# A change to a kernel

A Trainium2 kernel in Tile for eight cores. Each change is traced through the code before it is run; then its result is given, and at the end why.

## The inputs

From the reference program:

~~~python
kernel_name = 'mk_perceiver_d1_seqx_r4_56fbec'
~~~

The reference program's inputs, by name, type and shape, before any split over the cores:

~~~text
x: bfloat16 [128, 32, 256]
ctx_1024: bfloat16 [128, 257, 256]
L0_xattn_Wq: bfloat16 [256, 256]
L0_xattn_bq: bfloat16 [256]
L0_xattn_Wk: bfloat16 [256, 256]
L0_xattn_bk: bfloat16 [256]
L0_xattn_Wv: bfloat16 [256, 256]
L0_xattn_bv: bfloat16 [256]
L0_xattn_Wo: bfloat16 [256, 256]
L0_xattn_bo: bfloat16 [256]
L0_attn_in_w: bfloat16 [512, 256]
L0_attn_in_b: bfloat16 [512]
L0_attn_conv_w: bfloat16 [512, 1, 3]
L0_attn_conv_b: bfloat16 [512]
L0_attn_x_proj_w: bfloat16 [80, 512]
L0_attn_x_proj_b: bfloat16 [80]
L0_attn_dt_w: bfloat16 [512, 64]
L0_attn_dt_b: bfloat16 [512]
L0_attn_A_log: bfloat16 [512, 16]
L0_attn_D_param: bfloat16 [512]
L0_attn_out_w: bfloat16 [256, 512]
L0_attn_out_b: bfloat16 [256]
L0_ffn_w_gate: bfloat16 [1024, 256]
L0_ffn_w_up: bfloat16 [1024, 256]
L0_ffn_w_down: bfloat16 [256, 1024]
~~~

## The kernel

This version passes the check below.

~~~python
import concourse.bass as bass
from concourse import mybir
_BF = mybir.dt.bfloat16
_F16 = mybir.dt.float16
_F32 = mybir.dt.float32
_A = mybir.AluOpType
_F = mybir.ActivationFunctionType
_X = mybir.AxisListType.X
def input_shard_spec():
    ax = ("core_a", "core_b", "hbm")
    return {"x": (ax, None, None), "ctx_1024": (ax, None, None)}
def kernel(tc, ins, outs):
    nc = tc.nc
    x, ctx, out = ins["x"], ins["ctx_1024"], outs[0]
    V, S, G, T, D = nc.vector, nc.scalar, nc.gpsimd, nc.tensor, nc.sync
    NB, L, C = 16, 32, 256
    NT = 4
    with (
        tc.sbuf_pool(name="cst", bufs=1) as cp,
        tc.sbuf_pool(name="wk", bufs=2) as wp,
        tc.psum_pool(name="ps", bufs=2) as pp,
        tc.tile_pool(name="dr", bufs=1, space=bass.MemoryType.DRAM) as dp,
    ):
        pA_cm = tc.sbuf_pool(name="pA", bufs=1)
        pA = pA_cm.__enter__()
        def sa(shape, dt, name):
            return pA.tile(shape, dt, name=name)
        def sb(shape, dt, name):
            return cp.tile(shape, dt, name=name)
        def pbank(name="mm", bufs=5):
            return pp.tile([128, 512], _F32, name=name, tag=name, bufs=bufs)
        def ptr(name="tp", dt=_BF, bufs=3):
            return pp.tile([128, 1024], dt, name=name, tag="tp", bufs=bufs)
        def ldw(eng, name, key, pat, shape, mk=sa, **kw):
            t = mk(shape, _BF, name)
            eng.dma_start(out=t[:], in_=ins[key].rearrange(pat, **kw))
            return t
        ms = tc.manual_schedule()
        ms.__enter__()
        x_sb = sa([128, NT, C], _BF, "x_sb")
        xna = sa([128, NT, C], _BF, "xna")
        xnv = x.rearrange("(g b) l c -> (b l) g c", b=4)
        for k in range(2):
            (S, D)[k].dma_start(out=xna[:, k * 2:k * 2 + 2, :], in_=xnv[:, k * 2:k * 2 + 2, :])
        ident = sb([128, 128], _BF, "ident")
        G.memset(ident[:], 1.0)
        G.affine_select(out=ident[:], in_=ident[:], pattern=[[-1, 128]], compare_op=_A.is_equal,
                        fill=0.0, base=0, channel_multiplier=1)
        half = sb([128, 4], _F32, "half")
        G.memset(half[:], -0.5)
        wq = ldw(S, "wq", "L0_xattn_Wq", "(k p) c -> p k c", [128, 2, C], p=128)
        wk = ldw(S, "wkk", "L0_xattn_Wk", "(k p) c -> p k c", [128, 2, C], p=128)
        ctx_sb = sa([128, NB, 2, C], _BF, "ctx_sb")
        for g in range(4):
            D.dma_start(out=ctx_sb[:, g * 4:(g + 1) * 4],
                        in_=ctx[g * 4:(g + 1) * 4, 0:256, :].rearrange("b (p j) c -> p b j c", j=2))
        ctl = sa([16, C], _BF, "ctl")
        sm = sb([128, 104], _BF, "sm")
        with nc.allow_non_contiguous_dma(reason="small bias columns"):
            G.dma_start(out=sm[:, 92:94], in_=ins["L0_xattn_bq"].rearrange("(k p) -> p k", p=128))
        G.dma_start(out=ctl[:], in_=ctx[:, 256, :])
        G.dma_start(out=sm[:, 0:64], in_=ins["L0_attn_A_log"].rearrange("(p k) n -> p (k n)", k=4))
        G.dma_start(out=sm[:, 64:76], in_=ins["L0_attn_conv_w"].rearrange("(p k) o w -> p (k o w)", k=4))
        xv = x.rearrange("b (t l) c -> l b t c", t=NT)
        for l in range(8):
            (S if l < 2 else D).dma_start(out=x_sb[l * 16:(l + 1) * 16, :, :], in_=xv[l])
        wo = ldw(D, "wo", "L0_xattn_Wo", "(k p) c -> p k c", [128, 2, C], p=128)
        wv = ldw(D, "wv", "L0_xattn_Wv", "(k p) c -> p k c", [128, 2, C], p=128)
        inw = ldw(D, "inw", "L0_attn_in_w", "(p k) c -> p k c", [128, 4, C], k=4)
        xpw = ldw(D, "xpw", "L0_attn_x_proj_w", "a b -> a b", [80, 512])
        dtw = ldw(D, "dtw", "L0_attn_dt_w", "(p k) c -> p k c", [128, 4, 64], k=4)
        outw = ldw(D, "outw", "L0_attn_out_w", "(k p) d -> p k d", [128, 2, 512], mk=sb, p=128)
        wg = ldw(D, "wg", "L0_ffn_w_gate", "(p k) c -> p k c", [128, 8, C], mk=sb, k=8)
        wu = ldw(D, "wu", "L0_ffn_w_up", "(p k) c -> p k c", [128, 8, C], mk=sb, k=8)
        wd = ldw(D, "wd", "L0_ffn_w_down", "(k p) i -> p k i", [128, 2, 1024], mk=sb, p=128)
        def ln_bn(src):
            st = wp.tile([128, 6], _F32, name="st", tag="st", bufs=4)
            V.bn_stats(st[:], src)
            return st
        def ln_stats(src, k, mvt):
            V.bn_aggr(mvt[:, k, :], ln_bn(src)[:])
        def ln_rstd(mvt, rs, a, b):
            V.tensor_scalar(rs[:, a:b], mvt[:, a:b, 1], 1e-5, None, _A.add)
            G.tensor_tensor(rs[:, a:b], rs[:, a:b], half[:, a:b], _A.pow)
        xnT = sa([128, 2, 512], _BF, "xnT")
        mva = sa([128, NT, 2], _F32, "mva")
        rsa = sa([128, NT], _F32, "rsa")
        ctl128 = sa([128, C], _BF, "ctl128")
        V.memset(ctl128[:], 0.0)
        sts = [ln_bn(xna[:, t, :]) for t in range(NT)]
        for t in range(NT):
            V.bn_aggr(mva[:, t, :], sts[t][:])
        ln_rstd(mva, rsa, 0, NT)
        q = G
        q.dma_start(out=sm[:, 76:80], in_=ins["L0_attn_in_b"].rearrange("(p k) -> p k", k=4))
        q.dma_start(out=sm[:, 80:84], in_=ins["L0_attn_conv_b"].rearrange("(p k) -> p k", k=4))
        q.dma_start(out=sm[:, 84:88], in_=ins["L0_attn_dt_b"].rearrange("(p k) -> p k", k=4))
        q.dma_start(out=sm[:, 88:92], in_=ins["L0_attn_D_param"].rearrange("(p k) -> p k", k=4))
        with nc.allow_non_contiguous_dma(reason="small bias columns"):
            q.dma_start(out=sm[:, 94:96], in_=ins["L0_xattn_bv"].rearrange("(k p) -> p k", p=128))
            q.dma_start(out=sm[0:80, 96:97], in_=ins["L0_attn_x_proj_b"].rearrange("(p o) -> p o", o=1))
        ctlb = sa([128, 4, C], _BF, "ctlb")
        for b in range(4):
            G.dma_start(out=ctlb[b * 32:(b + 1) * 32, :, :],
                        in_=ctx.rearrange("(g b) s c -> b s g c", b=4)[b, 256:257].broadcast_to([32, 4, C]))
        bob = sa([128, C], _BF, "bob")
        q.dma_start(out=bob[:], in_=ins["L0_xattn_bo"].rearrange("(o c) -> o c", o=1).broadcast_to([128, C]))
        oub = sb([128, C], _BF, "oub")
        q.dma_start(out=oub[:], in_=ins["L0_attn_out_b"].rearrange("(o c) -> o c", o=1).broadcast_to([128, C]))
        identh = sb([128, 128], _F16, "identh")
        G.tensor_copy(identh[:], ident[:])
        onesf = sb([128, 128], _F32, "onesf")
        G.memset(onesf[:], 1.0)
        hp = sa([128, 4, 34 * 16], _BF, "hp")
        for h in range(4):
            G.memset(hp[:, h, 0:16], 0.0)
            G.memset(hp[:, h, 33 * 16:34 * 16], 0.0)
        dtT = sb([80, 4, 128], _BF, "dtT")
        G.memset(dtT[:], 0.0)
        neg192 = sb([128, 1], _F32, "neg192")
        G.memset(neg192[:], -192.0)
        neg1536 = sb([128, 1], _F32, "neg1536")
        G.memset(neg1536[:], -1536.0)
        def w4(dst, pt):
            return dst
        m1 = sa([128, 2, C], _BF, "m1")
        ps = pbank()
        for k in range(2):
            for o in range(2):
                T.matmul(ps[:, k * 256:(k + 1) * 256], wq[:, o, k * 128:(k + 1) * 128], wk[:, o, :],
                         start=(o == 0), stop=(o == 1))
        S.activation(m1[:].rearrange("p k c -> p (k c)"), ps[:], _F.Copy, scale=1.0 / 16.0)
        ctT = sa([128, 2, NB, 258], _BF, "ctT")
        def ctx_tr(b2, eng):
            pt = ptr()
            ptv = pt[:].rearrange("p (k b j t) -> p k b j t", k=2, b=2, j=2)
            for k in range(2):
                for b in range(2):
                    for j in range(2):
                        T.transpose(ptv[:, k, b, j, :], ctx_sb[:, b2 * 2 + b, j, k * 128:(k + 1) * 128], ident[:])
            pt4 = pt[:].rearrange("p (k b s) -> p k b s", k=2, b=2)
            if eng is V:
                V.tensor_copy(ctT[:, :, b2 * 2:b2 * 2 + 2, 0:256], pt4)
            else:
                S.activation(ctT[:, :, b2 * 2:b2 * 2 + 2, 0:256], pt4, _F.Copy)
        ctx_tr(0, S)
        ctx_tr(1, S)
        pt = ptr()
        ptv = pt[:].rearrange("p (k t) -> p k t", k=2)
        for t in range(NT):
            xn = pA.tile([128, C], _BF, name="xn", tag="xn", bufs=4)
            V.tensor_scalar(xn[:], xna[:, t, :], mva[:, t, 0:1], rsa[:, t:t + 1], _A.subtract, _A.mult)
            for k in range(2):
                T.transpose(ptv[:, k, t * 128:(t + 1) * 128], xn[:, k * 128:(k + 1) * 128], ident[:])
        V.tensor_copy(xnT[:, 0, :], pt[:, 0:512])
        S.activation(xnT[:, 1, :], pt[:, 512:1024], _F.Copy)
        xnTl = sa([128, 2, 512], _BF, "xnTl")
        qb = sb([128, 2], _F32, "qb")
        ps = pbank()
        for k in range(2):
            for o in range(2):
                T.matmul(ps[:, k:k + 1], wk[:, o, k * 128:(k + 1) * 128], sm[:, 92 + o:93 + o],
                         start=(o == 0), stop=(o == 1))
        V.tensor_scalar(qb[:], ps[:, 0:2], 1.0 / 16.0, None, _A.mult)
        ctx_tr(2, V)
        qT = sa([128, 2, 512], _BF, "qT")
        for k in range(2):
            ps = pbank()
            for c in range(2):
                T.matmul(ps[:], m1[:, c, k * 128:(k + 1) * 128], xnT[:, c, :], start=(c == 0), stop=(c == 1))
            if k == 0:
                S.activation(qT[:, k, :], ps[:], _F.Identity, bias=qb[:, k:k + 1])
            else:
                V.tensor_scalar(qT[:, k, :], ps[:], qb[:, k:k + 1], None, _A.add)
        ctx_tr(3, S)
        V.tensor_copy(ctl128[0:16, :], ctl[:])
        pt = ptr()
        for k in range(2):
            T.transpose(pt[:, k * 128:(k + 1) * 128], ctl128[:, k * 128:(k + 1) * 128], ident[:])
        for k in range(2):
            V.tensor_copy(ctT[:, k, :, 256], pt[:, k * 128:k * 128 + 16])
        sf = sb([128, 104], _F32, "sf")
        V.tensor_copy(sf[:, 0:96], sm[:, 0:96])
        V.tensor_copy(sf[0:80, 96:97], sm[0:80, 96:97])
        negA = sb([128, 64], _F32, "negA")
        S.activation(negA[:], sf[:, 0:64], _F.Exp)
        G.tensor_scalar(negA[:], negA[:], -1.0, 0.0, _A.mult, _A.add)
        xb = sa([128, NT, C], _F32, "xb")
        for t in range(NT):
            G.tensor_tensor(xb[:, t, :], x_sb[:, t, :], bob[:], _A.add)
        diag = sb([128, 12, 128], _BF, "diag")
        diagA = sb([128, 64, 128], _BF, "diagA")
        attT = sa([128, 2, 512], _BF, "attT")
        P, sr, PT, at, lt = [], [], [], [], []
        for g in range(4):
            ps = pbank()
            for b in range(4):
                for k in range(2):
                    T.matmul(ps[b * 32:(b + 1) * 32, 0:257],
                             qT[:, k, (g * 4 + b) * 32:(g * 4 + b + 1) * 32],
                             ctT[:, k, g * 4 + b, 0:257], start=(k == 0), stop=(k == 1),
                             tile_position=(0, b * 32))
            if g < 2:
                ctx_tr(g * 2 + 4, V)
                ctx_tr(g * 2 + 5, S)
            nm = sa([128, 1], _F32, "nm%d" % g)
            V.tensor_reduce(nm[:], ps[:, 0:257], _X, _A.max, negate=True)
            P.append(sa([128, 258], _BF, "P%d" % g))
            sr.append(sa([128, 2], _F32, "sr%d" % g))
            S.activation(P[g][:, 0:257], ps[:, 0:257], _F.Exp, bias=nm[:], accum_out=sr[g][:, 0:1])
        woT = sa([128, 2, C], _BF, "woT")
        wovT = sa([128, 2, C], _BF, "wovT")
        bvb = sa([128, 2, 128], _BF, "bvb")
        def base(t):
            ps = pbank()
            tl = slice(t * 128, (t + 1) * 128)
            for k in range(2):
                T.matmul(ps[:, 0:256], bvb[:, k, :], woT[:, k, :], start=(k == 0), stop=False)
            for k in range(2):
                T.matmul(ps[:, 0:256], xnTl[:, k, tl], woT[:, k, :], start=False, stop=(k == 1))
            V.tensor_tensor(xb[:, t, :], ps[:, 0:256], xb[:, t, :], _A.add)
        def pt_stage(g):
            pt = ptr()
            for j in range(2):
                T.transpose(pt[:, j * 128:(j + 1) * 128], P[g][:, j * 128:(j + 1) * 128], ident[:])
            PT.append(pA.tile([128, 2, 128], _BF, name="PT", tag="PT", bufs=4))
            V.tensor_copy(PT[g][:].rearrange("p j t -> p (j t)"), pt[:, 0:256])
            V.tensor_copy(sr[g][:, 1:2], P[g][:, 256:257])
            V.reciprocal(sr[g][:, 0:1], sr[g][:, 0:1])
            V.tensor_tensor(sr[g][:, 1:2], sr[g][:, 1:2], sr[g][:, 0:1], _A.mult)
            lt.append(pA.tile([128, C], _BF, name="lt", tag="lt", bufs=4))
            G.tensor_scalar(lt[g][:], ctlb[:, g, :], sr[g][:, 1:2], 1.0, _A.mult, _A.mult)
        def av_stage(g):
            ps2 = pbank()
            for b in range(4):
                for j in range(2):
                    T.matmul(ps2[b * 32:(b + 1) * 32, 0:256], PT[g][:, j, b * 32:(b + 1) * 32],
                             ctx_sb[:, g * 4 + b, j, :], start=(j == 0), stop=(j == 1),
                             tile_position=(0, b * 32))
            at.append(pA.tile([128, C], _BF, name="at", tag="at", bufs=4))
            V.scalar_tensor_tensor(at[g][:], ps2[:, 0:256], sr[g][:, 0:1], lt[g][:], _A.mult, _A.add)
        def at_stage(g):
            pt = ptr()
            for k in range(2):
                T.transpose(pt[:, k * 128:(k + 1) * 128], at[g][:, k * 128:(k + 1) * 128], ident[:])
            S.activation(attT[:].rearrange("p k (l b) -> p k b l", b=16)[:, :, g * 4:(g + 1) * 4, :],
                         pt[:, 0:256].rearrange("p (k b l) -> p k b l", k=2, b=4), _F.Copy)
        asum = sb([128, 8], _F32, "asum")
        ws = sb([128, 8], _F32, "ws")
        wgT = sb([128, 2, 1024], _BF, "wgT")
        wuT = sb([128, 2, 1024], _BF, "wuT")
        wdT = sb([128, 8, C], _BF, "wdT")
        owT = sb([128, 4, C], _BF, "owT")
        def q_abs(i):
            jnk = wp.tile([128, 1024], _BF, name="jnk", tag="gs")
            wf = (wg, wu, wd)[i][:].rearrange("p k c -> p (k c)")
            for k in range(2):
                S.activation(jnk[:], wf[:, k * 1024:(k + 1) * 1024], _F.Abs, accum_out=asum[:, k * 3 + i:k * 3 + i + 1])
        def q_scale():
            ps = pbank()
            for k in range(2):
                T.matmul(ps[:, 0:3], onesf[:], asum[:, k * 3:k * 3 + 3], start=(k == 0), stop=(k == 1))
            V.tensor_scalar(ws[:, 0:3], ps[:, 0:3], 1.0 / 262144.0, 1e-5, _A.mult, _A.max)
            V.reciprocal(ws[:, 3:6], ws[:, 0:3])
            V.tensor_scalar(ws[:, 0:3], ws[:, 0:3], 1.0 / 127.0, None, _A.mult)
        def q_round(i, eng):
            tb = (wg, wu, wd)[i][:].rearrange("p k c -> p (k c)")
            eng.tensor_scalar(tb, tb, ws[:, 3 + i:4 + i], 192.0, _A.mult, _A.add)
            V.tensor_scalar(tb, tb, 193.0, 191.0, _A.min, _A.max)
        def q_tr(i, c, eng):
            tb = (wg, wu, wd)[i][:].rearrange("p k c -> p (k c)")
            pt = ptr()
            if i < 2:
                dst = (wgT, wuT)[i][:, c, :]
                for k in range(8):
                    T.transpose(pt[:, k * 128:(k + 1) * 128], tb[:, k * 256 + c * 128:k * 256 + (c + 1) * 128], ident[:])
            else:
                tbv = tb.rearrange("p (o i k) -> p o k i", o=2, k=8)
                dst = wdT[:, c * 4:(c + 1) * 4, :].rearrange("p k c -> p (k c)")
                for k in range(4):
                    for o in range(2):
                        T.transpose(pt[:, k * 256 + o * 128:k * 256 + (o + 1) * 128], tbv[:, o, c * 4 + k, :], ident[:])
            if eng is V:
                V.tensor_scalar(dst, pt[:], -192.0, None, _A.add)
            else:
                S.activation(dst, pt[:], _F.Identity, bias=neg192[:])
        def mkdiagA(a, b, eng):
            for k in range(a, b):
                if eng is S:
                    S.activation(diagA[:, k, :], ident[:], _F.Copy, scale=negA[:, k:k + 1])
                else:
                    eng.tensor_scalar(diagA[:, k, :], ident[:], negA[:, k:k + 1], 1.0, _A.mult, _A.mult)
        pt = ptr()
        for m in range(2):
            for o in range(2):
                T.transpose(pt[:, m * 256 + o * 128:m * 256 + (o + 1) * 128], wo[:, o, m * 128:(m + 1) * 128], ident[:])
        S.activation(woT[:].rearrange("p k c -> p (k c)"), pt[:, 0:512], _F.Copy)
        for m in range(2):
            V.tensor_copy(bvb[:, m, :], sm[:, 94 + m:95 + m].broadcast_to([128, 128]))
        ps = pbank()
        for c in range(2):
            for m in range(2):
                T.matmul(ps[:, c * 256:(c + 1) * 256], wv[:, m, c * 128:(c + 1) * 128], woT[:, m, :],
                         start=(m == 0), stop=(m == 1))
        S.activation(wovT[:].rearrange("p k c -> p (k c)"), ps[:], _F.Copy)
        G.tensor_copy(xnTl[:, 0, :].rearrange("p (l b) -> p b l", b=16), xnT[:, 0, :].rearrange("p (b l) -> p b l", b=16))
        G.tensor_copy(xnTl[:, 1, :].rearrange("p (l b) -> p b l", b=16), xnT[:, 1, :].rearrange("p (b l) -> p b l", b=16))
        q_abs(0)
        pt_stage(0)
        pt_stage(1)
        pt_stage(2)
        av_stage(0)
        pt_stage(3)
        av_stage(1)
        at_stage(0)
        av_stage(2)
        at_stage(1)
        av_stage(3)
        base(0)
        base(1)
        at_stage(2)
        base(2)
        base(3)
        at_stage(3)
        for k in range(4):
            for w in range(3):
                G.tensor_scalar(diag[:, k * 3 + w, :], ident[:], sf[:, 64 + k * 3 + w:65 + k * 3 + w], 1.0, _A.mult, _A.mult)
        q_abs(1)
        q_abs(2)
        mkdiagA(0, 6, G)
        x1 = sb([128, NT, C], _F32, "x1")
        xn1T = sa([128, 2, 512], _BF, "xn1T")
        def spin(n):
            ps = pbank()
            for _ in range(n):
                T.matmul(ps[:], ident[:], xnT[:, 0, :], start=True, stop=True)
        mvb = sa([128, NT, 2], _F32, "mvb")
        rsb = sa([128, NT], _F32, "rsb")
        for t in range(NT):
            ps = pbank()
            tl = slice(t * 128, (t + 1) * 128)
            for k in range(2):
                T.matmul(ps[:, 0:256], attT[:, k, tl], wovT[:, k, :], start=(k == 0), stop=(k == 1))
            V.tensor_tensor(x1[:, t, :], ps[:, 0:256], xb[:, t, :], _A.add)
            if t:
                sts[t - 1] = ln_bn(x1[:, t - 1, :])
            if t > 1:
                V.bn_aggr(mvb[:, t - 2, :], sts[t - 2][:])
            if t == 3:
                ln_rstd(mvb, rsb, 0, 2)
        sts[3] = ln_bn(x1[:, 3, :])
        V.bn_aggr(mvb[:, 2, :], sts[2][:])
        V.bn_aggr(mvb[:, 3, :], sts[3][:])
        ln_rstd(mvb, rsb, 2, 4)
        spin(4)
        inwT = sa([128, 2, 4, 128], _BF, "inwT")
        pt = ptr()
        ptv = pt[:].rearrange("p (k h d) -> p k h d", k=2, h=4)
        for k in range(2):
            for h in range(4):
                T.transpose(ptv[:, k, h, :], inw[:, h, k * 128:(k + 1) * 128], ident[:])
        S.activation(inwT[:].rearrange("p k h d -> p (k h d)"), pt[:], _F.Copy)
        q_scale()
        mkdiagA(6, 64, G)
        xpT = sb([128, 4, 80], _BF, "xpT")
        pt = ptr()
        for h in range(4):
            T.transpose(pt[:, h * 128:h * 128 + 80],
                        xpw[:].rearrange("a (p k) -> a k p", k=4)[:, h, :], ident[0:80, 0:80])
        V.tensor_copy(xpT[:], pt[:, 0:512].rearrange("p (h a) -> p h a", h=4)[:, :, 0:80])
        pt = ptr()
        for h in range(4):
            T.transpose(pt[0:64, h * 128:(h + 1) * 128], dtw[:, h, :], ident[:])
        V.tensor_copy(dtT[0:64].rearrange("p h d -> p (h d)"), pt[0:64, 0:512])
        pt1 = ptr()
        ptv = pt1[:].rearrange("p (k t) -> p k t", k=2)
        for t in range(NT):
            xn = pA.tile([128, C], _BF, name="xn1", tag="xn", bufs=4)
            V.tensor_scalar(xn[:], x1[:, t, :], mvb[:, t, 0:1], rsb[:, t:t + 1], _A.subtract, _A.mult)
            for k in range(2):
                T.transpose(ptv[:, k, t * 128:(t + 1) * 128], xn[:, k * 128:(k + 1) * 128], ident[:])
        V.tensor_copy(xn1T[:, 0, :], pt1[:, 0:512])
        S.activation(xn1T[:, 1, :], pt1[:, 512:1024], _F.Copy)
        uT = sb([128, 4, 512], _BF, "uT")
        def inproj(h):
            ps = pbank()
            for k in range(2):
                T.matmul(ps[:], inwT[:, k, h, :], xn1T[:, k, :], start=(k == 0), stop=(k == 1))
            if h % 2:
                V.tensor_scalar(hp[:, h, 16:16 + 512], ps[:], sf[:, 76 + h:77 + h], None, _A.add)
            else:
                S.activation(hp[:, h, 16:16 + 512], ps[:], _F.Identity, bias=sf[:, 76 + h:77 + h])
        def conv(h):
            ps = pbank()
            for w in range(3):
                T.matmul(ps[:], diag[:, h * 3 + w, :], hp[:, h, w * 16:w * 16 + 512], start=(w == 0), stop=(w == 2))
            S.activation(uT[:, h, :], ps[:], _F.Silu, bias=sf[:, 80 + h:81 + h])
        inproj(0)
        inproj(1)
        q_round(0, V)
        inproj(2)
        conv(0)
        inproj(3)
        q_round(1, V)
        conv(1)
        conv(2)
        conv(3)
        xd = sb([80, 512], _BF, "xd")
        ps = pbank()
        for h in range(4):
            T.matmul(ps[0:80, :], xpT[:, h, :], uT[:, h, :], start=(h == 0), stop=(h == 3))
        V.tensor_scalar(xd[:], ps[0:80, :], sf[0:80, 96:97], None, _A.add)
        Bd = dp.tile([512, 16], _BF, name="Bd")
        Bdv = Bd[:].rearrange("(l n) b -> n l b", n=16)
        D.dma_start(out=Bdv, in_=xd[64:80, :].rearrange("n (l b) -> n l b", b=16))
        Bbc = sb([128, L * 256], _BF, "Bbc")
        for i in range(4):
            D.dma_start(out=Bbc[:, i * 2048:(i + 1) * 2048],
                        in_=Bd[i * 128:(i + 1) * 128, :].rearrange("(o a) b -> o (a b)", o=1).broadcast_to([128, 2048]))
        de = sb([128, 4, 512], _BF, "de")
        du = sb([128, 4, 512], _BF, "du")
        uD = sb([128, 4, 512], _BF, "uD")
        for h in range(4):
            ps = pbank()
            T.matmul(ps[:], dtT[:, h, :], xd[:], start=True, stop=True)
            S.activation(de[:, h, :], ps[:], _F.Softplus, bias=sf[:, 84 + h:85 + h])
            V.tensor_tensor(du[:, h, :], de[:, h, :], uT[:, h, :], _A.mult)
        for h in range(4):
            G.tensor_scalar(uD[:, h, :], uT[:, h, :], sf[:, 88 + h:89 + h], 1.0, _A.mult, _A.mult)
        for t in range(NT):
            G.tensor_tensor(x1[:, t, :], x1[:, t, :], oub[:], _A.add)
        pA_cm.__exit__(None, None, None)
        pB_cm = tc.sbuf_pool(name="pB", bufs=1, reuse_waits="tile")
        pB = pB_cm.__enter__()
        dq = [pB.tile([128, 8, 4, 16, 16], _F16, name="dA%d" % t, tag="dA", bufs=2) for t in range(NT)]
        cq = [pB.tile([128, 8, 4, 16, 16], _BF, name="cc%d" % t, tag="cc", bufs=3) for t in range(NT)]
        mine = [sb([128, C], _BF, "mine%d" % t) for t in range(NT)]
        mvc = sb([128, NT, 2], _F32, "mvc")
        rsc = sb([128, NT], _F32, "rsc")
        def exps(t):
            for h in range(4):
                for ng in range(4):
                    ps = pbank()
                    for n in range(4):
                        T.matmul(ps[:, n * 128:(n + 1) * 128], diagA[:, h * 16 + ng * 4 + n, :],
                                 de[:, h, t * 128:(t + 1) * 128], start=True, stop=True)
                    S.activation(dq[t][:, :, h, ng * 4:(ng + 1) * 4, :].rearrange("p l n b -> p n l b"),
                                 ps[:].rearrange("p (n l b) -> p n l b", n=4, l=8), _F.Exp)
        def dbu(eng, l):
            eng.tensor_tensor(
                cq[l // 8][:, l % 8],
                Bbc[:, l * 256:(l + 1) * 256].rearrange("p (o n b) -> p o n b", o=1, n=16).broadcast_to([128, 4, 16, 16]),
                du[:].rearrange("p h (l o b) -> p h l o b", o=1, b=16)[:, :, l].broadcast_to([128, 4, 16, 16]), _A.mult)
        def step(l):
            t, p = l // 8, l - 1
            tms = []
            for k in range(2):
                tm = wp.tile([128, 2, 16, 16], _BF, name="tm%d" % k, tag="tm%d" % k, bufs=2)
                V.tensor_tensor(tm[:], dq[t][:, l % 8, k * 2:k * 2 + 2], cq[p // 8][:, p % 8, k * 2:k * 2 + 2], _A.mult)
                tms.append(tm)
            for k in range(2):
                V.tensor_tensor(cq[t][:, l % 8, k * 2:k * 2 + 2], cq[t][:, l % 8, k * 2:k * 2 + 2], tms[k][:], _A.add)
        nps = {}
        def nsum(t, q):
            if q == 0:
                nps[t] = pbank()
            o = nps[t][:, q * 128:(q + 1) * 128]
            T.matmul(o, ident[:], uD[:].rearrange("p h (l b) -> p h l b", b=16)[:, :, t * 8 + q * 2:t * 8 + q * 2 + 2, :],
                     start=True, stop=False)
            for n in range(16):
                T.matmul(o, ident[:], cq[t][:, q * 2:q * 2 + 2, :, n, :].rearrange("p l h b -> p h l b"),
                         start=False, stop=(n == 15))
        def ffn(t):
            ps = nps[t]
            yT = wp.tile([128, 4, 128], _BF, name="yT", tag="yT")
            S.activation(yT[:].rearrange("p h (q m) -> p h q m", q=4), ps[:].rearrange("p (q h m) -> p h q m", q=4, h=4), _F.Copy)
            ps = pbank()
            for h in range(4):
                T.matmul(ps[:, 0:256], yT[:, h, :], owT[:, h, :], start=(h == 0), stop=(h == 3))
            yield 0
            x2 = wp.tile([128, C], _F32, name="x2", tag="x2", bufs=4)
            V.tensor_tensor(x2[:], ps[:, 0:256], x1[:, t, :], _A.add)
            ln_stats(x2[:], t, mvc)
            V.tensor_scalar(rsc[:, t:t + 1], mvc[:, t, 1:2], 1e-5, None, _A.add)
            G.tensor_tensor(rsc[:, t:t + 1], rsc[:, t:t + 1], half[:, 0:1], _A.pow)
            xn = wp.tile([128, C], _F32, name="xn2", tag="xn2")
            V.tensor_scalar(xn[:], x2[:], mvc[:, t, 0:1], None, _A.subtract)
            am = wp.tile([128, 4], _F32, name="am", tag="am")
            V.tensor_reduce(am[:, 0:1], xn[:], _X, _A.max, apply_absolute_value=True)
            yield 1
            V.tensor_scalar(am[:, 0:1], am[:, 0:1], rsc[:, t:t + 1], 1e-5, _A.mult, _A.max)
            V.reciprocal(am[:, 1:2], am[:, 0:1])
            V.tensor_scalar(am[:, 1:2], am[:, 1:2], rsc[:, t:t + 1], 127.0, _A.mult, _A.mult)
            xq = wp.tile([128, C], _F16, name="xq", tag="xq")
            V.tensor_scalar(xq[:], xn[:], am[:, 1:2], 1536.0, _A.mult, _A.add)
            sg = wp.tile([128, 2], _F32, name="sg", tag="sg")
            V.tensor_scalar(sg[:], ws[:, 0:2], am[:, 0:1], None, _A.mult)
            pt = ptr(dt=_F16)
            for k in range(2):
                T.transpose(pt[:, k * 128:(k + 1) * 128], xq[:, k * 128:(k + 1) * 128], identh[:])
            yield 2
            xqT = wp.tile([128, 2, 128], _BF, name="xqT", tag="xqT")
            V.tensor_scalar(xqT[:].rearrange("p k t -> p (k t)"), pt[:, 0:256], -1536.0, None, _A.add)
            gs = wp.tile([128, 1024], _BF, name="gs", tag="gs")
            hr = wp.tile([128, 1024], _BF, name="hr", tag="hr")
            pu = []
            us = wp.tile([128, 1024], _BF, name="us", tag="us", bufs=1)
            for i in range(2):
                ps = pbank()
                for k in range(2):
                    T.matmul(ps[:], xqT[:, k, :], wgT[:, k, i * 512:(i + 1) * 512], start=(k == 0), stop=(k == 1))
                S.activation(gs[:, i * 512:(i + 1) * 512], ps[:], _F.Silu, scale=sg[:, 0:1])
                ps = pbank()
                for k in range(2):
                    T.matmul(ps[:], xqT[:, k, :], wuT[:, k, i * 512:(i + 1) * 512], start=(k == 0), stop=(k == 1))
                if t == NT - 1:
                    pu.append(ps[:])
                else:
                    S.activation(us[:, i * 512:(i + 1) * 512], ps[:], _F.Copy)
                    pu.append(us[:, i * 512:(i + 1) * 512])
            yield 3
            ah = wp.tile([128, 4], _F32, name="ah", tag="ah")
            for i in range(2):
                V.tensor_tensor(hr[:, i * 512:(i + 1) * 512], pu[i], gs[:, i * 512:(i + 1) * 512], _A.mult)
                V.tensor_reduce(ah[:, i:i + 1], hr[:, i * 512:(i + 1) * 512], _X, _A.max, apply_absolute_value=True)
            yield 4
            V.tensor_scalar(ah[:, 0:1], ah[:, 0:1], ah[:, 1:2], sg[:, 1:2], _A.max, _A.mult)
            V.tensor_scalar(ah[:, 0:1], ah[:, 0:1], 1e-5, None, _A.max)
            V.reciprocal(ah[:, 1:2], ah[:, 0:1])
            V.tensor_scalar(ah[:, 1:2], ah[:, 1:2], sg[:, 1:2], 127.0, _A.mult, _A.mult)
            hq = wp.tile([128, 1024], _F16, name="hq", tag="hq")
            V.tensor_scalar(hq[:], hr[:], ah[:, 1:2], 1536.0, _A.mult, _A.add)
            V.tensor_scalar(ah[:, 2:3], ah[:, 0:1], ws[:, 2:3], None, _A.mult)
            hqT = wp.tile([128, 8, 128], _BF, name="hqT", tag="hqT")
            hqv = hq[:].rearrange("p (k i) -> p k i", k=8)
            pts = []
            for j in range(2):
                pt = ptr(dt=_F16)
                pts.append(pt)
                for k in range(4):
                    T.transpose(pt[:, k * 128:(k + 1) * 128], hqv[:, j * 4 + k, :], identh[:])
            yield 5
            hd = hqT[:].rearrange("p k t -> p (k t)")
            if t == NT - 1:
                V.tensor_scalar(hd[:, 0:512], pts[0][:, 0:512], -1536.0, None, _A.add)
            else:
                S.activation(hd[:, 0:512], pts[0][:, 0:512], _F.Identity, bias=neg1536[:])
            S.activation(hd[:, 512:1024], pts[1][:, 0:512], _F.Identity, bias=neg1536[:])
            ps = pbank()
            for k in range(8):
                T.matmul(ps[:, 0:256], hqT[:, k, :], wdT[:, k, :], start=(k == 0), stop=(k == 7))
            yield 6
            V.scalar_tensor_tensor(mine[t][:], ps[:, 0:256], ah[:, 2:3], x2[:], _A.mult, _A.add)
            yield 7
        exps(0)
        for l in range(5):
            dbu(V, l)
        q_tr(0, 0, V)
        q_tr(0, 1, V)
        q_tr(1, 0, S)
        q_tr(1, 1, S)
        pt = ptr()
        for h in range(4):
            for o in range(2):
                T.transpose(pt[:, h * 256 + o * 128:h * 256 + (o + 1) * 128],
                            outw[:, o, :].rearrange("a (p k) -> a k p", k=4)[:, h, :], ident[:])
        S.activation(owT[:].rearrange("p h c -> p (h c)"), pt[:], _F.Copy)
        for t in range(1, 2):
            exps(t)
        q_round(2, V)
        q_tr(2, 0, S)
        q_tr(2, 1, S)
        ld = 5
        offs = (2, 3, 4, 6, 7, 8, 10)
        fs = {}
        for l in range(1, L):
            step(l)
            while ld < min(L, 6 + int(l * 1.05)):
                dbu(G, ld)
                ld += 1
            if l % 2 == 1:
                nsum(l // 8, (l % 8) // 2)
            if l % 8 == 7:
                t = l // 8
                fs[t] = ffn(t)
                next(fs[t])
                if t + 2 < NT:
                    exps(t + 2)
            for t in range(NT - 1):
                e = l - (t * 8 + 7)
                if e in offs:
                    next(fs[t])
        for e in range(25, 45):
            for t in range(NT):
                if t < NT - 1 and 31 - (t * 8 + 7) >= 99:
                    continue
                k = L - 1 + (e - 24) - (t * 8 + 7)
                if k in offs:
                    next(fs[t])
        ms.__exit__(None, None, None)
        every = [dp.tile([8, 16, 8, C], _BF, name="ev%d" % t) for t in range(NT)]
        ov = out.rearrange("b (t l) c -> b t (l c)", t=NT)
        with tc.collective(replica_groups=[list(range(8))], shared_outs=[e[:] for e in every], sems=NT) as cc_:
            inc = [cc_.remote_dma_broadcast_einops(every[t][:], mine[t][:], remote_sem=cc_.sems[t], repeat="R (l b) f -> S R b l f", sizes={"b": 16})
                   for t in range(NT)]
            for t in range(NT):
                cc_.wait_inc(cc_.sems[t], inc[t], acquire=[every[t][:]])
        for t in range(NT):
            D.dma_start(out=ov[:, t], in_=every[t][:].rearrange("r b l c -> (r b) (l c)"))
        pB_cm.__exit__(None, None, None)
~~~

## The check

Each version is built for the chip and then run in the instruction-level simulator with its race detector on. The run must end, and the outputs must be finite and agree with the reference within bounds. A version can fail by a data race, a semaphore race, a deadlock, NaN or inf, wrong values, a read of memory that it has not written, or a refusal by the build. The simulator fills memory that was never written with NaN and refuses most reads of bytes that still belong to an earlier tile. Tile gives a tile its slot at its first write; tiles of one tag take their slots in the order in which the code first writes them, while other ready work may be reordered; a deadlock over slots is found when the kernel is built.

## Change 1, to the kernel above

~~~diff
--- before.py
+++ after.py
@@ -571,11 +571,11 @@
         q_tr(2, 0, S)
         q_tr(2, 1, S)
         ld = 5
-        offs = (2, 3, 4, 6, 7, 8, 10)
+        offt = ((3, 5, 6, 9, 10, 11, 13), (3, 5, 6, 9, 10, 11, 13), (3, 4, 5, 7, 8, 9, 10), (1, 2, 3, 4, 5, 6, 7))
         fs = {}
         for l in range(1, L):
             step(l)
-            while ld < min(L, 6 + int(l * 1.05)):
+            while ld < min(L, max(l + 2, 6 + int(l * 0.65) if l <= 8 else 11 + int((l - 8) * 0.95))):
                 dbu(G, ld)
                 ld += 1
             if l % 2 == 1:
@@ -588,14 +588,14 @@
                     exps(t + 2)
             for t in range(NT - 1):
                 e = l - (t * 8 + 7)
-                if e in offs:
+                if e in offt[t]:
                     next(fs[t])
         for e in range(25, 45):
             for t in range(NT):
                 if t < NT - 1 and 31 - (t * 8 + 7) >= 99:
                     continue
                 k = L - 1 + (e - 24) - (t * 8 + 7)
-                if k in offs:
+                if k in offt[t]:
                     next(fs[t])
         ms.__exit__(None, None, None)
         every = [dp.tile([8, 16, 8, C], _BF, name="ev%d" % t) for t in range(NT)]
~~~

### Trace

1. Hunk 1 replaces `offs` with `offt`, one seven-entry offset tuple per t, and changes the `dbu(G, ld)` bound, which touches tag `cc` (3 slots), `Bbc` and `du`. Hunk 2 looks up `offt[t]` in the main loop. It does so in the tail loop too. Both move the `ffn` stages, so they touch PSUM tags `mm` (5) and `tp` (3), and `wp` tags `x2, st, xn2, am, xq, sg, xqT, gs, hr, us, ah, hq, hqT`. No tile, shape or operand is new.

2. The bound parses as `max(l + 2, (6+int(.65l)) if l <= 8 else (11+int(.95(l-8))))`. Values of ld after each trip: l=1: 6; l=2, 3: 7; l=4: 8; l=5, 6: 9; l=7: 10; l=8, 9: 11; l=10: max(12, 12)=12; l=16: 18; l=23: max(25, 25)=25; l=29: 31; l=30: 32.

3. Does `step(l)` read an element of `cq` that `dbu` has not written? `step(l)` runs before that trip's `dbu`, so it needs ld ≥ l+1 from trip l-1. The `l + 2` term gives exactly that, and step 1 of the loop starts with ld=5. At l=9, ld is 11; at l=24, ld is 25, so element 24 exists; at l=31, ld is 32. All 32 elements are issued, each before its step. The product and add on V then depend on G's write through Tile's tracking.

4. Does `cc` run out of slots? `cq[3]` is first written by `dbu(24)`, now at l=23. `cq[0]` is last read by `nsum(0,3)` at l=7 and `step(8)`. Both come earlier in the code, so the slot wait looks backward. `cq[1]` (element 8, at l=5) and `cq[2]` take unused slots. First writes stay in order 0, 1, 2, 3.

5. Does each generator advance the right number of times? `ffn` yields eight times, 0 to 7; the first `next` is at l=8t+7, and seven more are needed.
 t=0: l=10, 12, 13, 16, 17, 18, 20.
 t=1: l=18, 20, 21, 24, 25, 26, 28.
 t=2: e=3, 4, 5, 7, 8 give l=26, 27, 28, 30, 31; the tail's k=8+(e-24) gives 9 and 10 at e=25, 26.
 t=3: k=e-24 gives 1 to 7 at e=25 to 31.
 In the tail t=0 starts at k=25 and t=1 at 17, beyond their tuples. Seven each, so no `StopIteration` and no missing `mine[t]`. No `fs[t]` is fetched before it is created, since the smallest main-loop offset is 3.

6. Can the longer holds exhaust `mm`? Writing tail trips as l=32 onward, the holds are: `nps` 1–7, 9–15, 17–23, 25–31; the stage-0 output until stage 1, 7–10, 15–18, 23–26, 31–32; the stage-6 output until stage 7, 18–20, 26–28, 32–33, 37–38. At l=18, t=0's stage 6 is issued before t=1's stage 1, so `nps[2]`, t=1's output and t=0's output make three. l=26 likewise makes three. The `exps` calls at l=7 and 15 meet one held output, and each of their 16 tiles is drained by its own Exp. Stage 3 of t=3 at 34 holds two `pu` tiles plus a passing one. Five slots suffice.

7. `tp`: stage 2 to 3 holds one at 12–13, 20–21, 27–28, 33–34; stage 5 to 6 holds two at 17–18, 25–26, 31–32, 36–37. None overlap, so at most two of three.

8. `us` has one slot: 13–16, 21–24, 28–30 are disjoint, and t=3 never writes it. `sg`: 12–17, 20–25, 27–31, 33–36. `ah`: 16–20, 24–28, 30–33, 35–38; two slots suffice, the third tile's predecessor by two being finished. `gs` and `hr` follow 13–17, 21–25, 28–31, 34–36. `xn2` and `am` end before the next begins. `x2` has four slots.

9. Could G and V wait on each other? G's `pow` on `rsc` at stage 1 follows only `dbu` calls already issued, and those wait on earlier `cq` accesses. Every dependence points to earlier code under `manual_schedule`, so no cycle arises. The Trainium skill says GpSimd and VectorE share a port pair by lock, which costs time only.

10. Values: `nsum` at odd l reads elements l-1 and l after their steps, as its code shows; arithmetic is untouched. The riskiest access is `step(l)` reading `cq` just ahead of G, and `l + 2` closes it. The forecast is a pass.

Verdict before the run: it passes the check (chance of passing: 95 in 100).

### Result

The version passed the check.

## Why change 1 passed

A near version read memory that it had not written, or went out of bounds:

~~~text
concourse.bass_interp.WorkerFailure: Worker process crashed during simulation: 1 (exit code 1), 3 (exit code 1), 5 (exit code 1), 8 (exit code 1)
Worker 1 raised RuntimeError: Attempt to read data for sbuf tensor cc3_830 (id: 119) accessed memory that's potentially conflicting with
- cc0_827 (line 436, id: 116)
(The other workers' errors are in this exception's `raised`, and on stderr.)
~~~

From that version to this one:

~~~diff
--- before.py
+++ after.py
@@ -576,5 +576,5 @@
         for l in range(1, L):
             step(l)
-            while ld < min(L, 6 + int(l * 0.65) if l <= 8 else 11 + int((l - 8) * 0.95)):
+            while ld < min(L, max(l + 2, 6 + int(l * 0.65) if l <= 8 else 11 + int((l - 8) * 0.95))):
                 dbu(G, ld)
                 ld += 1
~~~

The easiest place to break is the read of `cq[t][:, l % 8]` in `step(l)`. `step(l)` stands before its trip's `dbu` loop, so element l must have been written by the end of trip l-1, which needs `ld` ≥ l+1 there. This rule comes from the code's order.

The term `max(l + 2, ...)` guarantees it: after trip l, `ld` is at least min(32, l+2). Without it the rate 0.95 loses ground. At l=28 the bound is 11+int(19.0)=30, just enough for `step(29)`. At l=29 it is 11+int(19.95)=30 again, while `step(30)` needs 31. At l=30 it gives 31, and `step(31)` needs 32. With the term these become 31 and 32; on every other trip from 1 to 31 the term leaves the result unchanged.

The near version's `step(30)` therefore reads element 6 of `cc3` before `dbu(G, 30)`. Tag `cc` has `bufs=3`, so `cc3` takes the slot of `cc0`, and element 6's bytes still belong to `cc0`. The message names exactly `cc3_830` and `cc0_827`; that the reader is `step(30)` is likely, as no instruction is named. The old bound `6 + int(l * 1.05)` kept `ld` at least six ahead of l until the cap at 32.

On a chip. No chip run of this version is shown, and a pass in the simulator leaves that open.

The trace in hindsight. The forecast was right. Step 3 decided it: it set the need of `step(l)` against the bound and named `l + 2` as the line that meets it, and step 10 picked the same access as the riskiest. Step 2 gave the two values that matter, 31 at l=29 and 32 at l=30, though it did not say that the formula alone falls short only there. Step 9's claim that dependences point only backward leans on `manual_schedule`, whose behaviour is not printed. The pass settles for this build the doubts over slots of `cc`, `mm`, `tp` and `us`, and the count of `next` calls.

To carry over. When a producer's lead over a consumer in an unrolled loop is given by a rounded rate below one, tabulate the bound to the last trips and compare it with what the next trip reads. In a reused slot, a shortfall reads an earlier tile's bytes.
